# A change to a kernel

A Trainium2 kernel in Tile for eight cores. Each change is traced through the code before it is run; then its result is given, and at the end why.

## The inputs

From the reference program:

~~~python
kernel_name = 'mk_xattn_ffn_d1_seqx_r4_c7e211'
~~~

The reference program's inputs, by name, type and shape, before any split over the cores:

~~~text
x: bfloat16 [4, 512, 1024]
ctx_4096: bfloat16 [4, 64, 1024]
L0_xattn_Wq: bfloat16 [1536, 1024]
L0_xattn_Wk: bfloat16 [384, 1024]
L0_xattn_Wv: bfloat16 [384, 1024]
L0_xattn_Wo: bfloat16 [1024, 1536]
L0_ffn_w_gate: bfloat16 [2752, 1024]
L0_ffn_w_up: bfloat16 [2752, 1024]
L0_ffn_w_down: bfloat16 [1024, 2752]
~~~

## The kernel

This version passes the check below.

~~~python
from contextlib import ExitStack
from concourse import mybir, bass
from concourse.masks import make_identity
from concourse.libnrt import PhysicalAddress, get_dma_mask_from_physical, logical_to_physical_core_id
BF = mybir.dt.bfloat16
F32 = mybir.dt.float32
I8 = mybir.dt.int8
ALU = mybir.AluOpType
AF = mybir.ActivationFunctionType
X = mybir.AxisListType.X
POOL = mybir.EngineType.Pool
SCALE = 96.0 ** -0.5
GROUPS = [list(range(8))]
def input_shard_spec():
    eight = ("core_a", "core_b", "hbm")
    return {
        "x": (("core_a", "core_b"), None, None),
        "ctx_4096": (("core_a", "core_b"), None, None),
        "L0_xattn_Wq": ("hbm", None),
        "L0_xattn_Wk": ("hbm", None),
        "L0_xattn_Wv": ("hbm", None),
        "L0_xattn_Wo": (eight, None),
        "L0_ffn_w_gate": (eight, None),
        "L0_ffn_w_up": (eight, None),
        "L0_ffn_w_down": (eight, None),
    }
def kernel(tc, ins, outs):
    nc = tc.nc
    out = outs[0]
    x, ctx = ins["x"], ins["ctx_4096"]
    Wq, Wk, Wv, Wo = (ins["L0_xattn_" + n] for n in ("Wq", "Wk", "Wv", "Wo"))
    Wg, Wu, Wd = (ins["L0_ffn_w_" + n] for n in ("gate", "up", "down"))
    V, S, G, T = nc.vector, nc.scalar, nc.gpsimd, nc.tensor
    es = ExitStack()
    P0 = es.enter_context(tc.sbuf_pool(name="p0", bufs=1))
    idt = P0.tile([128, 128], BF, name="idt")
    make_identity(nc, idt[:])
    half = P0.tile([128, 1], F32, name="half")
    G.memset(half[:], -0.5)
    gu_all = [P0.tile([128, 8, 8, 344], BF, name="gu_all%d" % i) for i in range(2)]
    x1 = [P0.tile([128, 1024], F32, name="x1_%d" % c) for c in range(2)]
    xqT = [P0.tile([128, 8, 128], BF, name="xqT%d" % c) for c in range(2)]
    sx = [P0.tile([128, 1], F32, name="sx%d" % c) for c in range(2)]
    wsend = [P0.tile([128, 2752], BF, name="ws%d" % i) for i in range(2)]
    dsend = P0.tile([128, 22, 128], BF, name="dsend")
    def layernorm(pool, src, dst):
        st = pool.tile([128, 12], F32, name="bnst", bufs=3)
        mv = pool.tile([128, 4], F32, name="bnmv", bufs=3)
        V.bn_stats(st[:, 0:6], src[:, 0:512])
        V.bn_stats(st[:, 6:12], src[:, 512:1024])
        V.bn_aggr(mv[:, 0:2], st[:])
        V.tensor_scalar(mv[:, 2:3], mv[:, 1:2], 1e-5, None, ALU.add)
        G.tensor_tensor(mv[:, 3:4], mv[:, 2:3], half[:], ALU.pow)
        V.tensor_scalar(dst, src, mv[:, 0:1], mv[:, 3:4], ALU.subtract, ALU.mult)
    def absmax_scale(pool, am, s):
        n = s.shape[0]
        inv = pool.tile([128, 1], F32, name="inv", bufs=4)
        V.tensor_scalar(s, am, 1.0 / 127.0, 1e-8, ALU.mult, ALU.max)
        V.reciprocal(inv[0:n, :], s)
        return inv[0:n, :]
    def copy(eng, dst, src):
        if eng == "s":
            S.copy(dst, src)
        else:
            V.tensor_copy(dst, src)
    ae = ExitStack()
    A = ae.enter_context(tc.sbuf_pool(name="att", bufs=1))
    wo_all = A.tile([128, 8, 12, 128], BF, name="wo_all")
    aorecv = [A.tile([128, 1536], BF, name="aorecv%d" % c) for c in range(2)]
    wosend = A.tile([128, 12, 128], BF, name="wosend")
    qT = A.tile([128, 8, 512], BF, name="qT")
    kT = A.tile([128, 2, 576], BF, name="kT")
    v = A.tile([128, 4, 2, 96], BF, name="v")
    vc = A.tile([128, 2, 2, 96], BF, name="vc")
    xo = A.tile([128, 2, 1024], BF, name="xo")
    ee = ExitStack()
    E = ee.enter_context(tc.sbuf_pool(name="early", bufs=1, side="right"))
    PE1 = ee.enter_context(tc.psum_pool(name="ps1", bufs=1))
    pid = nc.sync.partition_id()
    G.memset(vc[:], 0.0)
    G.memset(dsend[:, 21, :], 0.0)
    scratch = gu_all[1][:].rearrange("p r k o -> p (r k o)")
    def slot(i):
        return scratch[:, i * 1024:(i + 1) * 1024]
    def load(a, *parts):
        for (r0, n, w, src) in parts:
            nc.sync.dma_start(out=a[r0:r0 + n, 0:w], in_=src)
        return a
    def bank():
        return PE1.tile([128, 512], F32, name="bk", bufs=8)
    def transpose_blocks(mk, src, rows, dst, ncol=8, evict="s"):
        t = mk()[:].bitcast(BF).rearrange("p (k r) -> p k r", k=8)
        for k in range(ncol):
            T.transpose(t[:, k, 0:rows], src[0:rows, k * 128:(k + 1) * 128], idt[0:rows, 0:rows])
        copy(evict, dst, t[:, 0:ncol, 0:rows])
    xnT = E.tile([128, 8, 640], BF, name="xnT")
    wkT = E.tile([128, 8, 192], BF, name="wkT")
    wvT = E.tile([128, 8, 192], BF, name="wvT")
    xt, wkv, wq = {}, {}, {}
    def load_x(t):
        xt[t] = load(slot(t), (0, 128, 1024, x[0, t * 128:(t + 1) * 128, :]))
    def load_kv(i, g):
        wkv[2 * i + g] = load(slot(5 + 2 * i + g), (0, 96, 1024, (Wk, Wv)[i][g * 96:(g + 1) * 96, :]))
    def load_q(i):
        g, j = i // 3, i % 3
        r0 = (4 * g + 3) * 96 + 32 * j
        wq[i] = load(slot(9 + i), (0, 96, 1024, Wq[(4 * g + j) * 96:(4 * g + j + 1) * 96, :]), (96, 32, 1024, Wq[r0:r0 + 32, :]))
    load_x(0)
    load_kv(0, 0)
    load_x(1)
    load_kv(0, 1)
    load_x(2)
    load_x(3)
    load_q(0)
    cx = load(slot(4), (0, 64, 1024, ctx[0]), (64, 64, 1024, ctx[0]))
    load_q(1)
    load_kv(1, 0)
    load_kv(1, 1)
    for i in range(2, 6):
        load_q(i)
    wo_nat = load(scratch[:, 15360:16896], (0, 128, 1536, Wo[:, :]))
    gu_nat = [[load(E.tile([128, 1024], BF, name="gun%d%d" % (wi, t)), (0, 128 if t < 2 else 88, 1024, W[t * 128:min(344, t * 128 + 128), :]))
               for t in range(3)] for wi, W in enumerate((Wg, Wu))]
    dn_nat = load(E.tile([128, 2752], BF, name="dn"), (0, 128, 2752, Wd[:, :]))
    for c in range(2):
        nc.sync.dma_start(out=xo[:, c, :], in_=x[0, bass.ds((pid % 2) * 128 + c * 256, 128), :])
    def x_trans(t):
        transpose_blocks(bank, xt[t], 128, xnT[:, :, t * 128:(t + 1) * 128], evict="vs"[t % 2])
    def prep_kv(i, wT):
        for g in range(2):
            transpose_blocks(bank, wkv[2 * i + g], 96, wT[:, :, g * 96:(g + 1) * 96], evict="sv"[g])
    wqT = {}
    wq_store = [xqT[0][:], xqT[1][:], x1[0][:].bitcast(BF)[:, 0:1024].rearrange("p (k r) -> p k r", k=8),
                x1[1][:].bitcast(BF)[:, 0:1024].rearrange("p (k r) -> p k r", k=8)]
    def wq_trans(i):
        wqT[i] = wq_store[i % 4]
        transpose_blocks(bank, wq[i], 128, wqT[i], evict="s")
    def q_proj(i):
        g, j = i // 3, i % 3
        ps = bank()
        for k in range(8):
            T.matmul(ps[:], lhsT=wqT[i][:, k, :], rhs=xnT[:, k, 0:512], start=k == 0, stop=k == 7)
        S.activation(qT[0:96, 4 * g + j, :], ps[0:96, :], AF.Copy, scale=SCALE)
        V.tensor_scalar(qT[32 * j:32 * j + 32, 4 * g + 3, :], ps[96:128, :], SCALE, None, ALU.mult)
    psc = []
    def k_proj(g):
        if g == 0:
            psc.append(bank())
        ps = bank()
        lt = [wkT[:, k, g * 96:g * 96 + 96] for k in range(8)]
        for k in range(8):
            T.matmul(ps[0:96, :], lhsT=lt[k], rhs=xnT[:, k, 0:512], start=k == 0, stop=k == 7)
        for k in range(8):
            T.matmul(psc[0][0:96, g * 64:g * 64 + 64], lhsT=lt[k], rhs=xnT[:, k, 512:576], start=k == 0, stop=k == 7)
        V.tensor_copy(kT[0:96, g, 0:512], ps[0:96, :])
        if g == 1:
            V.tensor_copy(kT[0:96, :, 512:576], psc[0][0:96, 0:128].rearrange("p (g n) -> p g n", g=2))
    def v_proj(t):
        ps = bank()
        for k in range(8):
            T.matmul(ps[:, 0:192], lhsT=xnT[:, k, t * 128:(t + 1) * 128], rhs=wvT[:, k, :], start=k == 0, stop=k == 7)
        pv = ps[:, 0:192].rearrange("p (g d) -> p g d", g=2)
        if t < 4:
            S.copy(v[:, t, :, :], pv)
        else:
            S.copy(vc[0:64, 0, :, :], pv[0:64])
            S.copy(vc[64:128, 1, :, :], pv[64:128])
    def scales(a, rows, widths):
        am = E.tile([128, 4], F32, name="wam", bufs=4)
        for i, (t, w) in enumerate(zip(a, widths)):
            V.tensor_reduce(out=am[0:rows, i:i + 1], in_=t[0:rows, 0:w], axis=X, op=ALU.max, apply_absolute_value=True)
        if len(a) > 1:
            V.tensor_reduce(out=am[0:rows, 3:4], in_=am[0:rows, 0:len(a)], axis=X, op=ALU.max)
        m = am[0:rows, 3:4] if len(a) > 1 else am[0:rows, 0:1]
        s = am[0:rows, 3:4]
        return s, absmax_scale(E, m, s)
    def requant(a, rows, n, s, inv, eng):
        i8 = E.tile([128, 1024], I8, name="wi8", bufs=2)
        S.activation(i8[0:rows, 0:n], a[0:rows, 0:n], AF.Copy, scale=inv)
        dq = E.tile([128, 1024], BF, name="wdq", bufs=3)
        eng.tensor_scalar(dq[0:rows, 0:n], i8[0:rows, 0:n], s, None, ALU.mult)
        return dq
    dqs = {}
    def quant_gu(wi, t):
        rows = 128 if t < 2 else 88
        a = gu_nat[wi][t]
        s, inv = scales([a], rows, [1024])
        dqs[wi, t] = requant(a, rows, 1024, s, inv, (G, V)[wi])
    def trans_gu(wi, t):
        rows = 128 if t < 2 else 88
        snd = wsend[wi][:].rearrange("p (k r) -> p k r", k=8)
        transpose_blocks(bank, dqs[wi, t], rows, snd[:, :, t * 128:t * 128 + rows], evict="sv"[t % 2])
    def trans_wo():
        transpose_blocks(bank, wo_nat[:, 0:1024], 128, wosend[:, 0:8, :], evict="v")
        transpose_blocks(bank, wo_nat[:, 1024:1536], 128, wosend[:, 8:12, :], ncol=4)
    dn = [dn_nat[:, c0:c0 + w] for (c0, w) in ((0, 1024), (1024, 1024), (2048, 704))]
    dns = []
    def quant_dn(i):
        if i == 0:
            dns.extend(scales(dn, 128, (1024, 1024, 704)))
        w = dn[i].shape[1]
        dqs["d", i] = requant(dn[i], 128, w, dns[0], dns[1], V)
    def trans_dn(i):
        dq = dqs["d", i]
        t = bank()[:].bitcast(BF).rearrange("p (k r) -> p k r", k=8)
        nb = dn[i].shape[1] // 128
        for k in range(nb):
            T.transpose(t[:, k, :], dq[:, k * 128:(k + 1) * 128], idt[:])
        if i == 2:
            T.transpose(t[0:64, nb, :], dq[:, 640:704], idt[:])
        copy("sv"[i % 2], dsend[:, 8 * i:8 * i + nb, :], t[:, 0:nb, :])
        if i == 2:
            S.copy(dsend[0:64, 21, :], t[0:64, nb, :])
    with tc.manual_schedule(engines={mybir.EngineType.PE}):
        layernorm(E, xt[0], xt[0])
        layernorm(E, xt[1], xt[1])
        prep_kv(0, wkT)
        x_trans(0)
        layernorm(E, xt[2], xt[2])
        x_trans(1)
        wq_trans(0)
        layernorm(E, xt[3], xt[3])
        transpose_blocks(bank, cx, 128, xnT[:, :, 512:640])
        wq_trans(1)
        x_trans(2)
        prep_kv(1, wvT)
        x_trans(3)
        wq_trans(2)
        quant_gu(0, 0)
        k_proj(0)
        wq_trans(3)
        k_proj(1)
        quant_gu(0, 1)
        q_proj(0)
        v_proj(0)
        v_proj(1)
        quant_gu(0, 2)
        q_proj(1)
        wq_trans(4)
        v_proj(2)
        v_proj(3)
        quant_gu(1, 0)
        q_proj(2)
        wq_trans(5)
        v_proj(4)
        quant_gu(1, 1)
        trans_wo()
        q_proj(3)
        trans_gu(0, 0)
        quant_gu(1, 2)
        q_proj(4)
        trans_gu(0, 1)
        q_proj(5)
        cc_cm = tc.collective(
            replica_groups=GROUPS,
            shared_outs=[wo_all[:], gu_all[0][:], gu_all[1][:], aorecv[0][:], aorecv[1][:]], sems=5)
        cc = cc_cm.__enter__()
        trans_gu(0, 2)
        i_wo = cc.remote_dma_broadcast_einops(
            wo_all[:].rearrange("p r k o -> p r (k o)"), wosend[:].rearrange("p k o -> p (k o)"),
            remote_sem=cc.sems[0], repeat="R p f -> S p R f")
        cc.wait_inc(cc.sems[0], i_wo, acquire=[wo_all[:]])
        def bcast_gu(wi):
            inc = cc.remote_dma_broadcast_einops(
                gu_all[wi][:].rearrange("p r k o -> p r (k o)"), wsend[wi][:],
                remote_sem=cc.sems[1 + wi], repeat="R p f -> S p R f")
            cc.wait_inc(cc.sems[1 + wi], inc, acquire=[gu_all[wi][:]])
        bcast_gu(0)
        quant_dn(0)
        trans_gu(1, 0)
        quant_dn(1)
        trans_gu(1, 1)
        quant_dn(2)
        trans_gu(1, 2)
        bcast_gu(1)
        for i in range(3):
            trans_dn(i)
    ee.close()
    le = ExitStack()
    L = le.enter_context(tc.sbuf_pool(name="late", bufs=1, side="right", reuse_waits="tile"))
    PS = le.enter_context(tc.psum_pool(name="ps2", bufs=1, reuse_waits="tile"))
    aosend = [L.tile([128, 768], BF, name="aosend%d" % q) for q in range(4)]
    pairs = [(q, g, hp) for q in range(4) for g in range(2) for hp in range(2)]
    at, atT = {}, {}
    scs = [PS.tile([128, 1536], F32, name="sc%d" % i) for i in range(2)]
    mps = [PS.tile([128, 512], F32, name="mp%d" % i) for i in range(2)]
    sc = {i: scs[i % 2] for i in range(len(pairs))}
    mp = {i: mps[i % 2] for i in range(len(pairs))}
    mp_turn = [0]
    def mp_tile():
        mp_turn[0] ^= 1
        return mps[mp_turn[0]]
    nms, sums, rcs = {}, {}, {}
    def maxes(i, e):
        win = sc[i][:, 0:576] if e == 0 else sc[i][:, 960:1536]
        return V.tensor_reduce(out=nms[i][e][:], in_=win, axis=X, op=ALU.max, negate=True)
    def exps(i):
        a = at[i] = L.tile([128, 1152], BF, name="at", bufs=3)
        sums[i] = L.tile([128, 2, 1], F32, name="rsum", bufs=4)
        for e in range(2):
            win = sc[i][:, 0:576] if e == 0 else sc[i][:, 960:1536]
            S.activation(a[:, e * 576:(e + 1) * 576], win, AF.Exp, bias=nms[i][e][:], accum_out=sums[i][:, e, :])
    def scores(i):
        q, g, hp = pairs[i]
        ps = sc[i]
        nms[i] = [L.tile([128, 1], F32, name="nm%d" % e, bufs=4) for e in range(2)]
        lt = [qT[0:96, 4 * g + 2 * hp + e, q * 128:(q + 1) * 128] for e in range(2)]
        main = [kT[0:96, g, 0:512], kT[0:96, g, 512:576]]
        free = [T.matmul(ps[:, 0:512], lhsT=lt[0], rhs=main[0], start=True, stop=True),
                T.matmul(ps[:, 512:576], lhsT=lt[0], rhs=main[1], start=True, stop=True),
                T.matmul(ps[:, 960:1024], lhsT=lt[1], rhs=main[1], start=True, stop=True)]
        m0 = maxes(i, 0)
        last = T.matmul(ps[:, 1024:1536], lhsT=lt[1], rhs=main[0], start=True, stop=True)
        tc.declare_no_dep(last.ins, m0.ins, reason="m0 reads banks 0 and 1, the matmul writes bank 2")
        if i - 2 in evict1:
            for f in free:
                tc.declare_no_dep(f.ins, evict1[i - 2].ins, reason="the copy reads bank 2, the matmul writes banks 0 and 1")
    evict1 = {}
    def trans(i):
        a = at[i]
        m0 = mp[i][:].bitcast(BF)[:, 0:512].rearrange("p (b t) -> p b t", b=4)
        m1 = sc[i][:].bitcast(BF)[:, 2048:2688].rearrange("p (b t) -> p b t", b=5)
        o = atT[i] = L.tile([128, 9, 128], BF, name="atT", bufs=2)
        for b in range(9):
            T.transpose(m0[:, b, :] if b < 4 else m1[:, b - 4, :], a[:, b * 128:(b + 1) * 128], idt[:])
        evict1[i] = V.tensor_copy(o[:, 4:9, :], m1)
        rcs[i] = L.tile([128, 2, 1], F32, name="rc", bufs=4)
        V.reciprocal(rcs[i][:], sums[i][:])
        S.copy(o[:, 0:4, :], m0)
    def pvs(i):
        q, g, hp = pairs[i]
        p = mp[i][:, 256:448]
        for e in range(2):
            o = p[:, e * 96:(e + 1) * 96]
            for b in range(4):
                T.matmul(o, lhsT=atT[i][:, 5 * e + b, :], rhs=v[:, b, g, :], start=b == 0, stop=False)
            T.matmul(o, lhsT=atT[i][:, 4, :], rhs=vc[:, e, g, :], start=False, stop=True)
        hd = (4 * g + 2 * hp) * 96
        V.tensor_tensor(aosend[q][:, hd:hd + 192].rearrange("p (h d) -> p h d", h=2), p.rearrange("p (h d) -> p h d", h=2),
                        rcs[i][:].to_broadcast([128, 2, 96]), ALU.mult)
    def exchange(c):
        for arm in tc.SwitchCoreId([POOL], n=256):
            r = arm.logical % 8
            h = r % 2
            for tgt, par in ((r ^ 1, 1 - h), (r, h)):
                phys = logical_to_physical_core_id(arm.logical - r + tgt, arm.node_id_4, trn_type="TRN2")
                pa = PhysicalAddress.from_phys(phys, node_id=arm.node_id_4)
                cc.remote_dma(aorecv[c][:, 768 * h:768 * h + 768], aosend[2 * c + par][:], remote_sem=cc.sems[3 + c],
                              pid=pa.pnc, routing_id=pa.rid,
                              dma_engine_mask=get_dma_mask_from_physical(arm.pa.phys, phys))
        cc.wait_inc(cc.sems[3 + c], 32, acquire=[aorecv[c][:]])
    def wo_proj(c):
        aoT = L.tile([128, 12, 128], BF, name="aoT", bufs=2)
        transpose_blocks(mp_tile, aorecv[c][:, 0:1024], 128, aoT[:, 0:8, :], evict="v")
        transpose_blocks(mp_tile, aorecv[c][:, 1024:1536], 128, aoT[:, 8:12, :], ncol=4)
        ps = scs[c]
        for hf in range(2):
            hs = slice(hf * 512, (hf + 1) * 512)
            for kk in range(12):
                T.matmul(ps[:, hs], lhsT=aoT[:, kk, :], rhs=wo_all[:, 4 * hf:4 * hf + 4, kk, :],
                         start=kk == 0, stop=kk == 11)
            V.tensor_tensor(x1[c][:, hs], ps[:, hs], xo[:, c, hs], ALU.add)
    xq = {}
    def ln2(c):
        xc = L.tile([128, 1024], F32, name="xc", bufs=2)
        layernorm(L, x1[c], xc[:])
        am = L.tile([128, 1], F32, name="xam", bufs=2)
        V.tensor_reduce(out=am[:], in_=xc[:], axis=X, op=ALU.max, apply_absolute_value=True)
        inv = absmax_scale(L, am[:], sx[c][:])
        i8 = L.tile([128, 1024], I8, name="xi8", bufs=1)
        S.activation(i8[:], xc[:], AF.Copy, scale=inv)
        xq[c] = L.tile([128, 1024], BF, name="xq", bufs=2)
        V.tensor_copy(xq[c][:], i8[:])
    def xq_trans(c):
        transpose_blocks(mp_tile, xq[c], 128, xqT[c][:], evict="v")
    n = len(pairs)
    with tc.manual_schedule(engines={mybir.EngineType.PE, mybir.EngineType.DVE, mybir.EngineType.Activation}):
        scores(0)
        maxes(0, 1)
        exps(0)
        scores(1)
        for i in range(n + 1):
            if i + 1 < n:
                maxes(i + 1, 1)
                exps(i + 1)
            if i < n:
                trans(i)
            if i > 0:
                pvs(i - 1)
                if i % 8 == 0:
                    exchange(i // 8 - 1)
            if i + 2 < n:
                scores(i + 2)
        wo_proj(0)
        ln2(0)
        wo_proj(1)
        ln2(1)
        xq_trans(0)
        xq_trans(1)
    cc_cm.__exit__(None, None, None)
    le.close()
    ae.close()
    F = es.enter_context(tc.sbuf_pool(name="ffn", bufs=1, reuse_waits="tile"))
    PF = es.enter_context(tc.psum_pool(name="ps3", bufs=1, reuse_waits="tile"))
    down_all = F.tile([128, 8, 22, 128], BF, name="down_all")
    with tc.collective(replica_groups=GROUPS, shared_outs=[down_all[:]], sems=1) as c2:
        inc = c2.remote_dma_broadcast_einops(
            down_all[:].rearrange("p r k o -> p r (k o)"), dsend[:].rearrange("p k o -> p (k o)"),
            remote_sem=c2.sems[0], repeat="R p f -> S p R f")
        c2.wait_inc(c2.sems[0], inc, acquire=[down_all[:]])
    hq = {}
    def gate_up(c):
        h = F.tile([128, 2752], F32, name="h", bufs=2)
        hm = F.tile([128, 8], F32, name="hm", bufs=2)
        for R in range(8):
            ps = PF.tile([128, 1024], F32, name="gu", bufs=3)
            for wi in range(2):
                for k in range(8):
                    T.matmul(ps[:, wi * 512:wi * 512 + 344], lhsT=xqT[c][:, k, :], rhs=gu_all[wi][:, R, k, :],
                             start=k == 0, stop=k == 7)
            sil = F.tile([128, 344], F32, name="sil", bufs=2)
            S.activation(sil[:], ps[:, 0:344], AF.Silu, scale=sx[c][:])
            hs = h[:, R * 344:(R + 1) * 344]
            V.scalar_tensor_tensor(hs, ps[:, 512:856], sx[c][:], sil[:], ALU.mult, ALU.mult)
            V.tensor_reduce(out=hm[:, R:R + 1], in_=hs, axis=X, op=ALU.max, apply_absolute_value=True)
        am = F.tile([128, 1], F32, name="ham", bufs=2)
        sh = F.tile([128, 1], F32, name="sh", bufs=2)
        V.tensor_reduce(out=am[:], in_=hm[:], axis=X, op=ALU.max)
        inv = absmax_scale(F, am[:], sh[:])
        q = F.tile([128, 2816], BF, name="hq", bufs=1)
        G.memset(q[:, 2752:2816], 0.0)
        for (c0, w) in ((0, 1024), (1024, 1024), (2048, 704)):
            i8 = F.tile([128, 1024], I8, name="hi8", bufs=2)
            S.activation(i8[:, 0:w], h[:, c0:c0 + w], AF.Copy, scale=inv)
            V.tensor_copy(q[:, c0:c0 + w], i8[:, 0:w])
        hq[c] = (q, sh)
    def down(c, w, done):
        q, sh = hq[c]
        hqT = F.tile([128, 22, 128], BF, name="hqT", bufs=2)
        mk = lambda: PF.tile([128, 512], F32, name="mm", bufs=2)
        for i, (c0, nb) in enumerate(((0, 8), (8, 8), (16, 6))):
            transpose_blocks(mk, q[:, c0 * 128:(c0 + nb) * 128], 128, hqT[:, c0:c0 + nb, :], ncol=nb, evict="vsv"[i])
        y = F.tile([128, 1024], BF, name="y", bufs=2)
        for p in range(1024 // w):
            hs = slice(p * w, (p + 1) * w)
            ps = PF.tile([128, 512], F32, name="gu", bufs=3)
            for k in range(22):
                T.matmul(ps[:, 0:w], lhsT=hqT[:, k, :], rhs=down_all[:, p * w // 128:(p + 1) * w // 128, k, :],
                         start=k == 0, stop=k == 21)
            V.scalar_tensor_tensor(y[:, hs], ps[:, 0:w], sh[:], x1[c][:, hs], ALU.mult, ALU.add)
            done(y, hs)
    gate_up(0)
    gate_up(1)
    fin = gu_all[0][:].rearrange("p r k o -> p (r k o)")[:, 0:16384].rearrange("p (c r d) -> p c r d", c=2, r=8)
    with tc.collective(replica_groups=GROUPS, shared_outs=[fin], sems=6) as c3:
        def send(c, sem):
            def f(y, hs):
                sm = sem.pop(0)
                for arm in tc.SwitchCoreId([POOL], n=256):
                    r = arm.logical % 8
                    phys = logical_to_physical_core_id(arm.logical - r, arm.node_id_4, trn_type="TRN2")
                    pa = PhysicalAddress.from_phys(phys, node_id=arm.node_id_4)
                    full = get_dma_mask_from_physical(arm.pa.phys, phys)
                    bits = [e for e in range(16) if full >> e & 1][:8]
                    c3.remote_dma(fin[:, c, r, hs], y[:, hs], remote_sem=sm, pid=pa.pnc, routing_id=pa.rid,
                                  dma_engine_mask=sum(1 << e for e in bits))
                    if r == 0:
                        c3.wait_inc(sm, 64, acquire=[fin[:, c, :, hs]])
                for r in range(8):
                    t0 = (2 * c + r % 2) * 128
                    [nc.sync, nc.scalar][r % 2].dma_start(out=out[r // 2, t0:t0 + 128, hs], in_=fin[:, c, r, hs])
            return f
        down(0, 512, send(0, list(c3.sems[0:2])))
        down(1, 256, send(1, list(c3.sems[2:6])))
    es.close()
~~~

## The check

Each version is built for the chip and then run in the instruction-level simulator with its race detector on. The run must end, and the outputs must be finite and agree with the reference within bounds. A version can fail by a data race, a semaphore race, a deadlock, NaN or inf, wrong values, a read of memory that it has not written, or a refusal by the build. The simulator fills memory that was never written with NaN and refuses most reads of bytes that still belong to an earlier tile. Tile gives a tile its slot at its first write; tiles of one tag take their slots in the order in which the code first writes them, while other ready work may be reordered; a deadlock over slots is found when the kernel is built.

## Change 1, to the kernel above

~~~diff
--- before.py
+++ after.py
@@ -349,17 +349,18 @@
                               pid=pa.pnc, routing_id=pa.rid,
                               dma_engine_mask=get_dma_mask_from_physical(arm.pa.phys, phys))
         cc.wait_inc(cc.sems[3 + c], 32, acquire=[aorecv[c][:]])
-    def wo_proj(c):
-        aoT = L.tile([128, 12, 128], BF, name="aoT", bufs=2)
-        transpose_blocks(mp_tile, aorecv[c][:, 0:1024], 128, aoT[:, 0:8, :], evict="v")
-        transpose_blocks(mp_tile, aorecv[c][:, 1024:1536], 128, aoT[:, 8:12, :], ncol=4)
-        ps = scs[c]
-        for hf in range(2):
-            hs = slice(hf * 512, (hf + 1) * 512)
-            for kk in range(12):
-                T.matmul(ps[:, hs], lhsT=aoT[:, kk, :], rhs=wo_all[:, 4 * hf:4 * hf + 4, kk, :],
-                         start=kk == 0, stop=kk == 11)
-            V.tensor_tensor(x1[c][:, hs], ps[:, hs], xo[:, c, hs], ALU.add)
+    aoT = {}
+    def ao_trans(c, stores):
+        aoT[c] = L.tile([128, 12, 128], BF, name="aoT", bufs=2)
+        for (c0, nb, mk, eng) in ((0, 8, stores[0], "v"), (8, 4, stores[1], "s")):
+            transpose_blocks(lambda: mk[:, 0:512], aorecv[c][:, c0 * 128:(c0 + nb) * 128], 128, aoT[c][:, c0:c0 + nb, :], ncol=nb, evict=eng)
+    def wo_half(c, hf):
+        ps = scs[1 - hf]
+        hs = slice(hf * 512, (hf + 1) * 512)
+        for kk in range(12):
+            T.matmul(ps[:, 0:512], lhsT=aoT[c][:, kk, :], rhs=wo_all[:, 4 * hf:4 * hf + 4, kk, :],
+                     start=kk == 0, stop=kk == 11)
+        V.tensor_tensor(x1[c][:, hs], ps[:, 0:512], xo[:, c, hs], ALU.add)
     xq = {}
     def ln2(c):
         xc = L.tile([128, 1024], F32, name="xc", bufs=2)
@@ -369,10 +370,10 @@
         inv = absmax_scale(L, am[:], sx[c][:])
         i8 = L.tile([128, 1024], I8, name="xi8", bufs=1)
         S.activation(i8[:], xc[:], AF.Copy, scale=inv)
-        xq[c] = L.tile([128, 1024], BF, name="xq", bufs=2)
-        V.tensor_copy(xq[c][:], i8[:])
-    def xq_trans(c):
-        transpose_blocks(mp_tile, xq[c], 128, xqT[c][:], evict="v")
+        xq[c] = wsend[c][:, 0:1024]
+        V.tensor_copy(xq[c], i8[:])
+    def xq_trans(c, mk):
+        transpose_blocks(mk, xq[c], 128, xqT[c][:], evict="v")
     n = len(pairs)
     with tc.manual_schedule(engines={mybir.EngineType.PE, mybir.EngineType.DVE, mybir.EngineType.Activation}):
         scores(0)
@@ -391,12 +392,18 @@
                     exchange(i // 8 - 1)
             if i + 2 < n:
                 scores(i + 2)
-        wo_proj(0)
+            if i == n - 1:
+                ao_trans(0, (scs[0], scs[0][:, 512:1024]))
+        warm = L.tile([128, 1], F32, name="warm")
+        S.activation(warm[:], half[:], AF.Silu)
+        wo_half(0, 0)
+        wo_half(0, 1)
+        ao_trans(1, (mps[0], mps[1]))
         ln2(0)
-        wo_proj(1)
+        wo_half(1, 0)
+        wo_half(1, 1)
+        xq_trans(0, lambda: mps[0])
         ln2(1)
-        xq_trans(0)
-        xq_trans(1)
     cc_cm.__exit__(None, None, None)
     le.close()
     ae.close()
@@ -409,6 +416,8 @@
             remote_sem=c2.sems[0], repeat="R p f -> S p R f")
         c2.wait_inc(c2.sems[0], inc, acquire=[down_all[:]])
     hq = {}
+    def mm_tile():
+        return PF.tile([128, 512], F32, name="mm", bufs=2)
     def gate_up(c):
         h = F.tile([128, 2752], F32, name="h", bufs=2)
         hm = F.tile([128, 8], F32, name="hm", bufs=2)
@@ -437,9 +446,8 @@
     def down(c, w, done):
         q, sh = hq[c]
         hqT = F.tile([128, 22, 128], BF, name="hqT", bufs=2)
-        mk = lambda: PF.tile([128, 512], F32, name="mm", bufs=2)
         for i, (c0, nb) in enumerate(((0, 8), (8, 8), (16, 6))):
-            transpose_blocks(mk, q[:, c0 * 128:(c0 + nb) * 128], 128, hqT[:, c0:c0 + nb, :], ncol=nb, evict="vsv"[i])
+            transpose_blocks(mm_tile, q[:, c0 * 128:(c0 + nb) * 128], 128, hqT[:, c0:c0 + nb, :], ncol=nb, evict="vsv"[i])
         y = F.tile([128, 1024], BF, name="y", bufs=2)
         for p in range(1024 // w):
             hs = slice(p * w, (p + 1) * w)
@@ -449,8 +457,10 @@
                          start=k == 0, stop=k == 21)
             V.scalar_tensor_tensor(y[:, hs], ps[:, 0:w], sh[:], x1[c][:, hs], ALU.mult, ALU.add)
             done(y, hs)
-    gate_up(0)
-    gate_up(1)
+    with tc.manual_schedule(engines={mybir.EngineType.PE}):
+        gate_up(0)
+        xq_trans(1, mm_tile)
+        gate_up(1)
     fin = gu_all[0][:].rearrange("p r k o -> p (r k o)")[:, 0:16384].rearrange("p (c r d) -> p c r d", c=2, r=8)
     with tc.collective(replica_groups=GROUPS, shared_outs=[fin], sems=6) as c3:
         def send(c, sem):
@@ -466,9 +476,9 @@
                                   dma_engine_mask=sum(1 << e for e in bits))
                     if r == 0:
                         c3.wait_inc(sm, 64, acquire=[fin[:, c, :, hs]])
-                for r in range(8):
-                    t0 = (2 * c + r % 2) * 128
-                    [nc.sync, nc.scalar][r % 2].dma_start(out=out[r // 2, t0:t0 + 128, hs], in_=fin[:, c, r, hs])
+                for par in range(2):
+                    dst = out.rearrange("b (t p) d -> p t b d", p=128)[:, 2 * c + par, :, hs]
+                    nc.sync.dma_start(out=dst, in_=fin[:, c, par:8:2, hs])
             return f
         down(0, 512, send(0, list(c3.sems[0:2])))
         down(1, 256, send(1, list(c3.sems[2:6])))
~~~

### Trace

1. The diff, in order.
 - `wo_proj` is split into `ao_trans(c, stores)` (tag `aoT`, transposes in given PSUM) and `wo_half(c, hf)` (accumulator `scs[1 - hf]`, columns 0:512).
 - `xq[c]` moves from an `L` tile to `wsend[c][:, 0:1024]`; `xq_trans` takes a PSUM maker.
 - `ao_trans(0, …)` enters the pair loop at `i == 15`; `warm` is added; the tail is reordered.
 - `mm_tile` (tag `mm`) replaces `mk`.
 - Both `gate_up` calls and `xq_trans(1)` sit in a PE manual schedule.
 - Eight output DMAs become two per call, all on sync.

2. Is the maker in `ao_trans` well formed? `mk[:, 0:512]` on tile `scs[0]` gives 512 fp32; on `scs[0][:, 512:1024]` it gives the second bank. `transpose_blocks` applies `[:]`, bitcasts to 1024 bf16 and splits into 8 blocks of 128. The lambda runs inside its own loop trip, so late binding does no harm. Trip 1 covers columns 0:1024 into `aoT[:, 0:8]`; trip 2 covers 1024:1536 with `ncol=4` into `aoT[:, 8:12]`. All 12 blocks are written.

3. Is `scs[0]` free at i = 15? Pair 14 uses `scs[0]`. Its `exps(14)` ran at i = 13, and `trans(14)` at i = 14 used bf16 2048:2688, which is fp32 1024:1344, bank 2. `scores(16)` does not exist. `ao_trans(0)` writes banks 0 and 1, last read by `maxes` and `exps(14)`, and bank 1 also by `maxes(14, 1)`. Tile tracks these reads. The waived pairs are `last` against `m0` of one pair, and `free` of pair i against `evict1[i - 2]`; none names a new transpose. Closed.

4. Is `aorecv[0]` filled? `exchange(0)` is issued at i = 8 and its `wait_inc(..., 32, acquire=[aorecv[c][:]])` precedes i = 15. Two sends of 16 each give 32. The peer sends at its own i = 8 without needing anything from `ao_trans`. No cycle is possible there.

5. Tail PSUM use. `wo_half(0, 0)` writes bank 0 of `scs[1]`, last used by pair 15. `wo_half(0, 1)` writes bank 0 of `scs[0]` after the DVE eviction of `ao_trans(0)`. `ao_trans(1)` uses `mps[0]`, whose last reader is the multiply of `pvs(14)`, and `mps[1]`, whose last reader is that of `pvs(15)`. `wo_half(1, 0)` and `(1, 1)` follow the adds of core tile 0. `xq_trans(0)` reuses `mps[0]` after the DVE copy into `aoT[1]`. Each reuse is an ordinary tracked write after read. Each accumulation starts with `start=kk == 0` and holds the only open group in its bank.

6. Do halves land in the right columns? hf = 0 uses `wo_all[:, 0:4, kk, :]`, 4 × 128 = 512 columns into `x1[:, 0:512]`; hf = 1 uses 4:8 into 512:1024. Both match the removed code.

7. Fixed order on PE, DVE and ACT: `ao_trans(1)` waits for `exchange(1)`, issued at i = 16 after `pvs(15)`. That needs `aosend[2]` and `aosend[3]`, all produced earlier on every queue. `ln2(0)` precedes `xq_trans(0)`. No instruction waits on a later one. `warm` reads `half`, set by `G.memset`; its result is finite and unused. The tag `aoT` has two slots and two tiles.

8. Can `V.tensor_copy(xq[c], i8[:])` overwrite `wsend[c]` while it is still being sent? `bcast_gu` reads `wsend[wi]` by remote DMA. The printed `wait_inc` on `cc.sems[1 + wi]` counts arrivals here, which do not prove that the outgoing copies have been read. The order must come from Tile's record of the DMA as a reader of `wsend`. `wsend` is a tile handed to the call as an operand, and Tile traces write-after-read and makes the DMA semaphores. The helper's local completion is not printed. The passing kernel reuses sent memory (`wosend`, `aosend`) only after `cc_cm.__exit__`, so it does not settle this case. No printed line waives the edge; some risk remains.

9. Who writes `wsend[1][:, 0:1024]` before `xq_trans(1)`? `ln2(1)` does, in `P0`, which stays open until `es.close()`. `xqT[1]` is likewise in `P0`; its earlier use as a `wq` store ended in `q_proj(5)`. `xq_trans(1)` writes it before `gate_up(1)` reads it in code order.

10. PSUM in `PF`: `gu` 3 × 2 banks and `mm` 2 × 1 bank make 8. SBUF: `L` loses two 2048-byte `xq` tiles and gains a small `warm`.

11. Does the manual PE order deadlock with `hq` at `bufs=1`? `q` of `gate_up(1)` needs the slot of `q` of `gate_up(0)`, released only by the transposes of `down(0)`, which come after the block. The PE work in the block is 128 matmuls, 8 transposes, 128 matmuls. The second set needs `gu` slots, released by Silu, multiply and reduce into `h`, which has two slots. None needs the second `q`. Only PE is pinned, so the memset and copies to `q` may wait while PE goes on to `down(0)`. `hi8` with two slots may hold back the third activation, yet ACT is unpinned and the eviction of `down(0)` can be placed ahead. A deadlock would need the block's exit to act as a barrier, which nothing printed shows.

12. Output DMA. `out` is 4 × 512 × 1024; the view gives `p t b d`, indexed at t = 2c + par, so rows (2c + par)·128 + p. For par = 1, `1:8:2` is r = 1, 3, 5, 7, b = 0..3 = r // 2, and the old `t0` used the same r % 2. Both sides are 128 × 4 × w. Partitions lead on the SBUF side and the last dim is contiguous, as the Trainium skill's DMA page asks. Descriptors: 128 × 4 / 16 = 32 per engine, far below 65,535. The read lies inside `acquire=[fin[:, c, :, hs]]`.

13. Weighing: indices, banks and orders close. The riskiest new access is the write to `wsend[c]` after its broadcast, covered by Tile's tracking of the DMA's source operand; next is the single `hq` slot across the block, closed by only PE being pinned. A pass is the forecast, with a data race or a build deadlock as the remaining risks.

Verdict before the run: it passes the check (chance of passing: 77 in 100).

### Result

The version passed the check.

## Why change 1 passed

A near version deadlocked:

~~~text
concourse.bass_interp.DeadlockException: Deadlock detected!
Tile gu_2556 (needed by I-2557, InstMatmult from kernel.py::428) is waiting for a slot of tag 'gu' (without tag= or offset=, a tile's tag is its name) of pool 'ps3' (bufs=3); all of that tag's slots are held by gu_2493, gu_2514, gu_2535.
If the tiles on a line above must be live at the same time, raise bufs= for their tag or give some of them another tag.
Core 0, ins I-2476, BassTilePoolBoundary (release boundary of pool late) from kernel.py::408 deadlocked waiting for instruction I-2680, InstMatmult from kernel.py::94 to complete in instruction I-2476
[cut]
~~~

From that version to this one:

~~~diff
--- before.py
+++ after.py
@@ -371,6 +371,6 @@
         i8 = L.tile([128, 1024], I8, name="xi8", bufs=1)
         S.activation(i8[:], xc[:], AF.Copy, scale=inv)
-        xq[c] = L.tile([128, 1024], BF, name="xq", bufs=2)
-        V.tensor_copy(xq[c][:], i8[:])
+        xq[c] = wsend[c][:, 0:1024]
+        V.tensor_copy(xq[c], i8[:])
     def xq_trans(c, mk):
         transpose_blocks(mk, xq[c], 128, xqT[c][:], evict="v")
@@ -477,6 +477,7 @@
                     if r == 0:
                         c3.wait_inc(sm, 64, acquire=[fin[:, c, :, hs]])
-                dst = out.rearrange("b (t p) d -> p b t d", p=128)[:, :, 2 * c:2 * c + 2, hs]
-                nc.sync.dma_start(out=dst, in_=fin[:, c, :, hs].rearrange("p (b t) d -> p b t d", b=4))
+                for par in range(2):
+                    dst = out.rearrange("b (t p) d -> p t b d", p=128)[:, 2 * c + par, :, hs]
+                    nc.sync.dma_start(out=dst, in_=fin[:, c, par:8:2, hs])
             return f
         down(0, 512, send(0, list(c3.sems[0:2])))
~~~

The riskiest spot is `xq_trans(1, mm_tile)`, which PE must issue after all of `gate_up(0)`, past `le.close()`. Its source is `xq[1]`. In the near version that was an `L.tile`, so the release of pool `late` had to wait for the transposes that read it. The message says this: the "release boundary of pool late" waits for I-2680, an InstMatmult from kernel.py::94, which fits the transposes in `transpose_blocks`.

The rest of the cycle is likely, since the message is cut. The `ffn` tiles written by the readers of `ps` (`sil`, `h`) wait for the released memory. Three `gu` tiles (gu_2493, gu_2514, gu_2535) then stay held, and the fourth trip's gu_2556 gets no slot. PE, fixed by `manual_schedule`, cannot pass that matmul to reach the transposes.

The present line `xq[c] = wsend[c][:, 0:1024]` puts the source in `P0`, open until `es.close()`, so `late` has no accessor behind `gate_up(0)`. The other hunk only reshapes the output DMAs, which read `fin` and touch no tile of `late`, so it does not remove the wait that the message names. The rule, taken from the message: a pool's release waits for every access of its tiles, so none may be queued behind work that has to wait for that release. The original kernel kept `L` tiles for `xq` safely, because both `xq_trans` calls preceded `le.close()`.

The trace in hindsight. The forecast was right, but no step tested the risk that the near version met. Step 9 came closest, noting that `wsend` is in `P0`, "which stays open until `es.close()`", yet used this only for who writes the bytes. Step 11 looked for a deadlock over `hq`, not over the release of `late` against the three `gu` slots. Step 11 has one false detail: a `gu` slot is released by the Silu, which writes `sil`, and the multiply, which writes `h`; the reduce reads `h` and writes `hm`, and never touches `ps`. Its conclusion about `hq` does not rest on that. Its sentence that a deadlock "would need the block's exit to act as a barrier" covers only the `hq` route; the message of the near version shows another route through the same block. Steps 8 and 11 rested partly on unprinted behaviour: the tracking of the broadcast's source, and the block's exit not acting as a barrier. The pass shows only that neither led to a fault in the build or the simulator; it does not show which mechanism orders the write to `wsend`, and no chip run is shown.

To carry over. When a read is moved past a pool's close on an engine with a fixed order, check which pool owns its source: if it is the closed one, the release waits for that read, and work queued ahead of it may need the released space.
